# Start-up of a two-layernorm attention and FFN kernel: tile-wise first block, earlier exactness flag for H1, and a deeper late weight-staging ring

A Trainium2 kernel in raw Bass, reviewed for correctness before it was run.

## The reference

~~~python
import numpy as np
import jax
import jax.numpy as jnp
def _softmax(x, axis=-1):
    return jax.nn.softmax(x, axis=axis)
def _gelu(x):
    return jax.nn.gelu(x, approximate=True)
def _silu(x):
    return jax.nn.silu(x)
def _sigmoid(x):
    return jax.nn.sigmoid(x)
def _layernorm(x, axis=-1, eps=1e-05):
    m = jnp.mean(x, axis=axis, keepdims=True)
    v = jnp.var(x, axis=axis, keepdims=True)
    return (x - m) / jnp.sqrt(v + eps)
def _scatter_add(tgt, idx, src, axis=0):
    return tgt.at[idx].add(src)
def _segment_sum(src, seg, n):
    return jax.ops.segment_sum(src, seg, n)
kernel_name = 'mk_seq_postln_d1_jaxref_r4_1a40e1'
def setup_inputs(seed: int=0):
    np.random.seed(seed)
    _w = jnp.asarray
    def _L0_attn_setup():
        import jax, jax.numpy as jnp
        import numpy as np
        import math
        B, N, E, D = (4, 2048, 256, 64)
        key = jax.random.key(seed)
        kx, kq, kk, kv, ko = jax.random.split(key, 5)
        x = jax.random.normal(kx, (B, N, E), dtype=jnp.float32)
        wq = jnp.sign(jax.random.normal(kq, (D, E), dtype=jnp.float32)) / math.sqrt(E)
        wk = jnp.sign(jax.random.normal(kk, (D, E), dtype=jnp.float32)) / math.sqrt(E)
        wv = jnp.sign(jax.random.normal(kv, (D, E), dtype=jnp.float32)) / math.sqrt(E)
        wo = jnp.sign(jax.random.normal(ko, (E, D), dtype=jnp.float32)) / math.sqrt(D)
        return {'x': x, 'wq': wq, 'wk': wk, 'wv': wv, 'wo': wo}
    _L0_attn_in = _L0_attn_setup()
    def _L0_ffn_setup():
        import jax, jax.numpy as jnp
        import numpy as np
        D_IN, D_HID = (256, 1024)
        def _ternary(key, shape):
            return jax.random.randint(key, shape, -1, 2).astype(jnp.float32)
        def _tlin(x, w, s):
            return jnp.einsum('bsi,oi->bso', x, w) * s
        key = jax.random.key(seed)
        ks = jax.random.split(key, 12)
        inv = lambda fan: 1.0 / np.sqrt(fan).astype(np.float32)
        return {'x': jax.random.normal(ks[0], (4, 512, D_IN), dtype=jnp.float32), 'w1_w': _ternary(ks[1], (D_HID, D_IN)), 'w1_s': jax.random.uniform(ks[2], (D_HID,), dtype=jnp.float32) * inv(D_IN), 'w2_w': _ternary(ks[3], (D_HID, D_IN)), 'w2_s': jax.random.uniform(ks[4], (D_HID,), dtype=jnp.float32) * inv(D_IN), 'h1_w': _ternary(ks[5], (D_HID, D_HID)), 'h1_s': jax.random.uniform(ks[6], (D_HID,), dtype=jnp.float32) * inv(D_HID), 'h2_w': _ternary(ks[7], (D_HID, D_HID)), 'h2_s': jax.random.uniform(ks[8], (D_HID,), dtype=jnp.float32) * inv(D_HID), 'w3_w': _ternary(ks[9], (D_IN, D_HID)), 'w3_s': jax.random.uniform(ks[10], (D_IN,), dtype=jnp.float32) * inv(D_HID)}
    _L0_ffn_in = _L0_ffn_setup()
    _d = {'L0_attn_x': _L0_attn_in['x'], 'L0_attn_wq': _L0_attn_in['wq'], 'L0_attn_wk': _L0_attn_in['wk'], 'L0_attn_wv': _L0_attn_in['wv'], 'L0_attn_wo': _L0_attn_in['wo'], 'L0_ffn_w1_w': _L0_ffn_in['w1_w'], 'L0_ffn_w1_s': _L0_ffn_in['w1_s'], 'L0_ffn_w2_w': _L0_ffn_in['w2_w'], 'L0_ffn_w2_s': _L0_ffn_in['w2_s'], 'L0_ffn_h1_w': _L0_ffn_in['h1_w'], 'L0_ffn_h1_s': _L0_ffn_in['h1_s'], 'L0_ffn_h2_w': _L0_ffn_in['h2_w'], 'L0_ffn_h2_s': _L0_ffn_in['h2_s'], 'L0_ffn_w3_w': _L0_ffn_in['w3_w'], 'L0_ffn_w3_s': _L0_ffn_in['w3_s']}
    _x0 = _d['L0_attn_x']
    _d['L0_attn_x'] = jax.random.normal(jax.random.fold_in(jax.random.key(seed), 1), (1, 4096, 256), dtype=_x0.dtype)
    del _x0
    return _d
def reference(L0_attn_x, L0_attn_wq, L0_attn_wk, L0_attn_wv, L0_attn_wo, L0_ffn_w1_w, L0_ffn_w1_s, L0_ffn_w2_w, L0_ffn_w2_s, L0_ffn_h1_w, L0_ffn_h1_s, L0_ffn_h2_w, L0_ffn_h2_s, L0_ffn_w3_w, L0_ffn_w3_s):
    def _L0_attn_ref(x, wq, wk, wv, wo):
        import jax, jax.numpy as jnp
        import numpy as np
        import math
        B, N, E, D = (4, 2048, 256, 64)
        Q = jnp.einsum('bne,de->bnd', x, wq)
        K = jnp.einsum('bne,de->bnd', x, wk)
        V = jnp.einsum('bne,de->bnd', x, wv)
        energy = jnp.einsum('bnd,bne->bde', K, V)
        context = jnp.einsum('bnd,bde->bne', Q, energy)
        context = context * jnp.asarray(math.sqrt(3.0 / D), dtype=context.dtype)
        out = jnp.einsum('bnd,ed->bne', context, wo)
        return out
    def _L0_ffn_ref(x, w1_w, w1_s, w2_w, w2_s, h1_w, h1_s, h2_w, h2_s, w3_w, w3_s):
        import jax, jax.numpy as jnp
        import numpy as np
        D_IN, D_HID = (256, 1024)
        def _ternary(key, shape):
            return jax.random.randint(key, shape, -1, 2).astype(jnp.float32)
        def _tlin(x, w, s):
            return jnp.einsum('bsi,oi->bso', x, w) * s
        h = jax.nn.silu(_tlin(x, w1_w, w1_s)) * _tlin(x, w2_w, w2_s)
        h = jax.nn.gelu(_tlin(h, h1_w, h1_s), approximate=False)
        h = jax.nn.gelu(_tlin(h, h2_w, h2_s), approximate=False)
        return _tlin(h, w3_w, w3_s)
    x = L0_attn_x
    x = _layernorm(x + _L0_attn_ref(x, L0_attn_wq, L0_attn_wk, L0_attn_wv, L0_attn_wo), axis=-1)
    x = _layernorm(x + _L0_ffn_ref(x, L0_ffn_w1_w, L0_ffn_w1_s, L0_ffn_w2_w, L0_ffn_w2_s, L0_ffn_h1_w, L0_ffn_h1_s, L0_ffn_h2_w, L0_ffn_h2_s, L0_ffn_w3_w, L0_ffn_w3_s), axis=-1)
    return x
_drawn_inputs = setup_inputs
def setup_inputs(seed=0):
    import zlib
    import numpy as np
    out = dict(_drawn_inputs(seed))
    spreads = {}
    factors = {'L0_ffn_w1_w': 8.0,
     'L0_ffn_w1_s': 8.0,
     'L0_ffn_w2_w': 8.0,
     'L0_ffn_w2_s': 8.0,
     'L0_ffn_h1_w': 8.0,
     'L0_ffn_h1_s': 8.0,
     'L0_ffn_h2_w': 8.0,
     'L0_ffn_h2_s': 8.0,
     'L0_ffn_w3_w': 8.0,
     'L0_ffn_w3_s': 8.0}
    for name, (base, spread) in spreads.items():
        noise = np.random.default_rng([zlib.crc32(name.encode()), seed]).standard_normal(out[name].shape)
        drawn = base * np.exp(spread * noise) if base else spread * noise
        out[name] = jnp.asarray(drawn.astype(out[name].dtype))
    for name, factor in factors.items():
        out[name] = (out[name] * factor).astype(out[name].dtype)
    return out
~~~

## The kernel before

This version passed the check below.

~~~python
import math
import concourse.bass as bass
from concourse import mybir
from contextlib import ExitStack
P = 128
TOK, E, D, HID = 4096, 256, 64, 1024
BLK = 512
NB = TOK // BLK
NCST = 4
TPB = BLK // P
EC = E // P
HC = HID // P
EPS = 1e-5
CTX_SCALE = math.sqrt(3.0 / D)
W1_AT, W2_AT = 0, EC * HID
H1_AT = 2 * EC * HID
H2_AT = H1_AT + HC * HID
W3_AT = H2_AT + HC * HID
W_COLS = W3_AT + HC * E
WCH = 1024
NCH = W_COLS // WCH
CH_L1, CH_H1, CH_H2, CH_W3 = 4, 12, 20, 22
EARLY = CH_H1
STAGES = 8
LATE = 2
RING = 4
TILES = 4 * HC
NG = 3
SPLITS = 3 * HC
FLAG2_AFTER = 6
TR_AFTER = 5
def build(nc, xT_in, xr_in, wkv_src, wq_in, wo_in, w1_in, w2_in, h1_in, h2_in, w3_in, sc_in, s3_in, out):
    f32, f32r, i32 = mybir.dt.float32, mybir.dt.float32r, mybir.dt.int32
    ALU, ACT, AX = mybir.AluOpType, mybir.ActivationFunctionType, mybir.AxisListType
    ctx = ExitStack()
    with ctx:
        def sb(name, shape, dt=f32):
            return ctx.enter_context(nc.sbuf_tensor(name, shape, dt))
        def sem(name):
            return ctx.enter_context(nc.semaphore(name))
        W = sb("W", [P, W_COLS], f32r)
        with nc.sbuf_tensor("stage", [P, STAGES, WCH], f32) as stage:
            pass
        hid = [None, sb("hid1", [P, 2, HC, BLK], f32r)]
        hid[0] = sb("hid0", [P, 2, HC, BLK], f32r)
        x1T = sb("x1T", [P, 2, EC, BLK], f32r)
        xbuf = sb("xbuf", [P, 4, TPB * E])
        late = sb("late", [P, LATE, WCH])
        sg = sb("sg", [P, 2, BLK])
        g = sb("g", [P, NG, BLK])
        scaled = sb("scaled", [P, TPB, E])
        M = sb("M", [P, EC, E])
        T1 = sb("T1", [D, E])
        ET = sb("ET", [D, D])
        wkv = sb("wkv", [P, EC, 2 * D])
        wq = sb("wq", [D, E])
        wo = sb("wo", [D, E])
        s3b = sb("s3b", [P, E])
        sc = sb("sc", [P, 4, HC])
        ident = sb("ident", [P, P])
        ones = sb("ones", [P, 1])
        nhalf = sb("nhalf", [P, TPB])
        eps = sb("eps", [P, TPB])
        st = [sb(f"st{i}", [P, TPB, 6]) for i in range(2)]
        mv = [sb(f"mv{i}", [P, TPB, 2]) for i in range(2)]
        ve = [sb(f"ve{i}", [P, TPB]) for i in range(2)]
        rstd = [sb(f"rstd{i}", [P, TPB]) for i in range(2)]
        lowf = sb("lowf", [P, 4])
        flag = sb("flag", [1, 4], i32)
        acc = ctx.enter_context(nc.psum_tensor("acc", [P, RING, BLK], f32))
        rows = ctx.enter_context(nc.psum_tensor("rows", [P, TPB, E], f32))
        trp = ctx.enter_context(nc.psum_tensor("trp", [P, EC, BLK], f32))
        kv = [scaled[:, 0:2, :].rearrange("p a e -> p (a e)"), scaled[:, 2:4, :].rearrange("p a e -> p (a e)")]
        wkv_in = sem("wkv_in")
        cst_in = sem("cst_in")
        made = sem("made")
        xf_in = [sem(f"xf_in{i}") for i in range(4)]
        staged = [sem(f"staged{i}") for i in range(STAGES)]
        staged_late = [sem(f"staged_late{i}") for i in range(LATE)]
        w_in = [sem(f"w_in{i}") for i in range(STAGES)]
        w_in_late = [sem(f"w_in_late{i}") for i in range(LATE)]
        kv_ready, kv_out = sem("kv_ready"), sem("kv_out")
        et_ready, et_out = sem("et_ready"), sem("et_out")
        t1_ready, t1_out = sem("t1_ready"), sem("t1_out")
        m_ready, m_out = sem("m_ready"), sem("m_out")
        fold_done, lowf_done = sem("fold_done"), sem("lowf_done")
        flagsum, flag_done = sem("flagsum"), sem("flag_done")
        tile_ready = sem("tile_ready")
        silu_done = sem("silu_done")
        h_made = sem("h_made")
        hi_done = sem("hi_done")
        split_done = sem("split_done")
        op_ready, w3_ready, tr_ready = sem("op_ready"), sem("w3_ready"), sem("tr_ready")
        w3_used = sem("w3_used")
        trhi_done, trlo_done = sem("trhi_done"), sem("trlo_done")
        sum_done = [sem(f"sum_done{i}") for i in range(2)]
        stats_done = [sem(f"stats_done{i}") for i in range(2)]
        aggr_done = [sem(f"aggr_done{i}") for i in range(2)]
        ve_done = [sem(f"ve_done{i}") for i in range(2)]
        rstd_done = [sem(f"rstd_done{i}") for i in range(2)]
        norm_done = [sem(f"norm_done{i}") for i in range(2)]
        stored = sem("stored")
        last_hi_done = sem("last_hi_done")
        tail_scaled, tail_sum, tail_stats, tail_aggr = sem("tail_scaled"), sem("tail_sum"), sem("tail_stats"), sem("tail_aggr")
        tail_ve, tail_rstd_done, tail_done = sem("tail_ve"), sem("tail_rstd_done"), sem("tail_done")
        weight_of = ([(w1_in, c) for c in range(EC)] + [(w2_in, c) for c in range(EC)]
                     + [(h1_in, k) for k in range(HC)] + [(h2_in, k) for k in range(HC)]
                     + [(w3_in, c) for c in range(HC * E // WCH)])
        def slot_of(i):
            if i < EARLY:
                k = i % STAGES
                return stage[:, k, :], i // STAGES, staged[k], w_in[k]
            k = (i - EARLY) % LATE
            return late[:, k, :], (i - EARLY) // LATE, staged_late[k], w_in_late[k]
        def chunk_landed(eng, i):
            _, before, _, landed = slot_of(i)
            eng.wait_ge(landed, 16 * (before + 1))
        block = ctx.enter_context(nc.Block())
        @block.sync
        def _(sp):
            sp.dma_start(wkv[:, :, :], wkv_src).then_inc(wkv_in, 16)
            def load(i):
                slot, before, arrived, landed = slot_of(i)
                if before:
                    sp.wait_ge(landed, 16 * before)
                src, c = weight_of[i]
                sp.dma_start(slot, src[:, c * WCH:(c + 1) * WCH]).then_inc(arrived, 16)
            def settle(i):
                slot, before, arrived, landed = slot_of(i)
                sp.wait_ge(arrived, 16 * (before + 1))
                sp.dma_start(W[:, i * WCH:(i + 1) * WCH].bitcast(f32), slot).then_inc(landed, 16)
            sp.wait_ge(xf_in[3], 16)
            load(0)
            load(1)
            for dst, src in ((wo[:, :], wo_in), (wq[:, :], wq_in), (sc[:, :, :], sc_in), (s3b[:, :], s3_in.partition_broadcast(P))):
                sp.dma_start(dst, src).then_inc(cst_in, 16)
            sp.wait_ge(xf_in[1], 16 * 2)
            settle(0)
            load(2)
            sp.wait_ge(xf_in[3], 16 * 2)
            load(3)
            for i in range(1, CH_L1):
                settle(i)
            for i in range(CH_L1, STAGES):
                load(i)
            for i in range(CH_L1, NCH):
                settle(i)
                ahead = CH_L1 if i < EARLY - CH_L1 else LATE
                if i == EARLY - CH_L1:
                    load(EARLY)
                    load(EARLY + 1)
                elif i + ahead < NCH and not EARLY - CH_L1 < i < EARLY:
                    load(i + ahead)
            def turn(b, par, more):
                nxt = 1 - par
                if more:
                    sp.wait_ge(op_ready, b)
                    sp.dma_start(xbuf[:, nxt, :], xT_in[:, bass.ds((b + 1) * TPB * E, TPB * E)]).then_inc(xf_in[nxt], 16)
                sp.wait_ge(norm_done[1], b)
                sp.dma_start(out[:, bass.ds((b - 1) * TPB * E, TPB * E)], xbuf[:, 2 + nxt, :]).then_inc(stored, 16)
                if more:
                    sp.wait_ge(stored, b * 16)
                    sp.dma_start(xbuf[:, 2 + nxt, :], xr_in[:, bass.ds((b + 1) * TPB * E, TPB * E)]).then_inc(xf_in[2 + nxt], 16)
            with sp.Fori(0, (NB - 2) // 2) as i:
                turn(i * 2 + 1, 1, True)
                turn(i * 2 + 2, 0, True)
            turn(NB - 1, 1, False)
            for q in range(TPB):
                sp.wait_ge(tail_done, q + 1)
                at = (NB - 1) * TPB * E + q * E
                sp.dma_start(out[:, at:at + E], xbuf[:, 3, q * E:(q + 1) * E]).then_inc(stored, 16)
            sp.wait_ge(stored, (NB - 1 + TPB) * 16)
        @block.gpsimd
        def _(pool):
            nc.gpsimd.memset(ident[:, :], 0.0).then_inc(made, 1)
            pool.wait_ge(made, 1)
            nc.gpsimd.affine_select(out=ident[:, :], in_=ident[:, :], compare_op=ALU.not_equal, fill=1.0, base=0,
                                    pattern=[[-1, P]], channel_multiplier=1).then_inc(made, 1)
            nc.gpsimd.memset(ones[:, :], 1.0).then_inc(made, 1)
            nc.gpsimd.memset(nhalf[:, :], -0.5).then_inc(made, 1)
            nc.gpsimd.memset(eps[:, :], EPS).then_inc(made, 1)
            pool.wait_ge(made, 5)
            def inverse_deviation(ln, n):
                pool.wait_ge(aggr_done[ln], n)
                nc.gpsimd.tensor_tensor(ve[ln][:, :], mv[ln][:, :, 1], eps[:, :], ALU.add).then_inc(ve_done[ln], 1)
                pool.wait_ge(ve_done[ln], n)
                nc.gpsimd.tensor_tensor(rstd[ln][:, :], ve[ln][:, :], nhalf[:, :], ALU.pow).then_inc(rstd_done[ln], 1)
            inverse_deviation(0, 1)
            for j in range(HC):
                pool.wait_ge(hi_done, j + 1)
                nc.gpsimd.tensor_tensor(hid[0][:, 1, j, :], g[:, j % NG, :], hid[0][:, 0, j, :].bitcast(f32),
                                        ALU.subtract).then_inc(split_done, 1)
            inverse_deviation(0, 2)
            with pool.Fori(0, NB - 2) as i:
                inverse_deviation(1, i + 1)
                inverse_deviation(0, i + 3)
            inverse_deviation(1, NB - 1)
            for q in range(TPB):
                pool.wait_ge(tail_aggr, q + 1)
                nc.gpsimd.tensor_tensor(ve[1][:, q:q + 1], mv[1][:, q, 1:2], eps[:, 0:1], ALU.add).then_inc(tail_ve, 1)
                pool.wait_ge(tail_ve, q + 1)
                nc.gpsimd.tensor_tensor(rstd[1][:, q:q + 1], ve[1][:, q:q + 1], nhalf[:, 0:1], ALU.pow).then_inc(tail_rstd_done, 1)
        @block.scalar
        def _(act):
            for f in range(NB):
                if f >= 4:
                    act.wait_ge(kv_ready, f - 3)
                act.dma_start(xbuf[:, f % 4, :], xT_in[:, f * TPB * E:(f + 1) * TPB * E]).then_inc(xf_in[f % 4], 16)
            for b in range(2):
                act.wait_ge(kv_ready, 5 + b)
                act.dma_start(xbuf[:, b, :], xT_in[:, b * TPB * E:(b + 1) * TPB * E]).then_inc(xf_in[b], 16)
            for b in range(2):
                act.wait_ge(kv_ready, 7 + b)
                act.dma_start(xbuf[:, 2 + b, :], xr_in[:, b * TPB * E:(b + 1) * TPB * E]).then_inc(xf_in[2 + b], 16)
            def hi_of_transposed(b):
                act.wait_ge(tr_ready, b + 1)
                for c in range(EC):
                    nc.scalar.copy(x1T[:, 0, c, :], trp[:, c, :]).then_inc(trhi_done, 1)
            def gated(b, par):
                dst = hid[par]
                for j in range(HC + 1):
                    if j < HC:
                        act.wait_ge(tile_ready, b * TILES + (2 * j + 1))
                        if j >= 2:
                            act.wait_ge(h_made, b * HC + (j - 1))
                        nc.scalar.activation(sg[:, j % 2, :], acc[:, (2 * j) % RING, :], ACT.Silu,
                                             scale=sc[:, 0, j:j + 1]).then_inc(silu_done, 1)
                    if j >= 1:
                        act.wait_ge(h_made, b * HC + j)
                        nc.scalar.copy(dst[:, 0, j - 1, :], g[:, (j - 1) % NG, :]).then_inc(hi_done, 1)
            def hidden(b, layer, dst, between=None):
                for j in range(HC):
                    n = layer * HC + j
                    t = (layer + 1) * HC + j
                    act.wait_ge(tile_ready, b * TILES + (t + 1))
                    act.wait_ge(split_done, b * SPLITS + (n - NG + 1))
                    src = acc[:, t % RING, :]
                    whole = nc.scalar.activation(g[:, n % NG, :], src, ACT.Gelu, scale=sc[:, 1 + layer, j:j + 1])
                    if n == SPLITS - 1:
                        whole.then_inc(hi_done, 1)
                    else:
                        nc.scalar.activation(dst[:, 0, j, :], src, ACT.Gelu, scale=sc[:, 1 + layer, j:j + 1]).then_inc(hi_done, 1)
                    if between and j == TR_AFTER + 1:
                        between()
            def turn(b, par, more):
                gated(b, par)
                hidden(b, 1, hid[1 - par])
                hidden(b, 2, hid[par], (lambda: hi_of_transposed(b + 1)) if more else None)
            act.wait_ge(made, 5)
            nc.scalar.activation(sg[:, 0, 0:1], ones[:, :], ACT.Silu)
            act.wait_ge(cst_in, 16 * NCST)
            hi_of_transposed(0)
            turn(0, 0, True)
            with act.Fori(0, (NB - 2) // 2) as i:
                turn(i * 2 + 1, 1, True)
                turn(i * 2 + 2, 0, True)
            turn(NB - 1, 1, False)
        @block.vector
        def _(dve):
            bits = scaled[:, :, :].rearrange("p t e -> p (t e)").bitcast(i32)
            folds = [0]
            def folded(instruction):
                folds[0] += 1
                instruction.then_inc(fold_done, 1)
                dve.wait_ge(fold_done, folds[0])
            def fold(first, i):
                if i > first:
                    chunk_landed(dve, i - 1)
                    chunk_landed(dve, i)
                    w = [W[:, k * WCH:(k + 1) * WCH].bitcast(i32) for k in (i - 1, i)]
                    folded(nc.vector.tensor_tensor(bits, w[0] if i == first + 1 else bits, w[1], ALU.bitwise_or))
            def low_bits(s):
                folded(nc.vector.tensor_scalar(bits, bits, 0xFFF, None, ALU.bitwise_and))
                nc.vector.tensor_reduce(lowf[:, s:s + 1], bits, AX.X, ALU.max).then_inc(lowf_done, 1)
            def flag_out(s):
                dve.wait_ge(flagsum, s + 1)
                nc.vector.tensor_scalar(flag[:, s:s + 1], rows[0:1, 0, s:s + 1], 0.0, None, ALU.is_gt).then_inc(flag_done, 1)
            for f in range(NB):
                dve.wait_ge(kv_ready, f + 1)
                if f >= 2:
                    dve.wait_ge(et_ready, f - 1)
                nc.vector.tensor_copy(kv[f % 2], acc[:, f % 2, :]).then_inc(kv_out, 1)
            dve.wait_ge(et_ready, NB)
            nc.vector.tensor_copy(ET[:, :], acc[0:D, 2, 0:D]).then_inc(et_out, 1)
            dve.wait_ge(t1_ready, 1)
            nc.vector.tensor_scalar(T1[:, :], acc[0:D, 3, 0:E], CTX_SCALE, None, ALU.mult).then_inc(t1_out, 1)
            dve.wait_ge(m_ready, 1)
            nc.vector.tensor_copy(M[:, :, :], rows[:, 0:4:2, :]).then_inc(m_out, 1)
            def stats(ln, n, par):
                y = xbuf[:, 2 + par, :].rearrange("p (t e) -> p t e", e=E)
                dve.wait_ge(sum_done[ln], n)
                for q in range(TPB):
                    last = nc.vector.bn_stats(st[ln][:, q, :], y[:, q, :])
                last.then_inc(stats_done[ln], 1)
                dve.wait_ge(cst_in, 16 * NCST)
                dve.wait_ge(stats_done[ln], n)
                for q in range(TPB):
                    last = nc.vector.bn_aggr(mv[ln][:, q, :], st[ln][:, q, :])
                last.then_inc(aggr_done[ln], 1)
            def normalise(ln, n, par):
                y = xbuf[:, 2 + par, :].rearrange("p (t e) -> p t e", e=E)
                dve.wait_ge(rstd_done[ln], n)
                for q in range(TPB):
                    last = nc.vector.tensor_scalar(y[:, q, :], y[:, q, :], mv[ln][:, q, 0:1], rstd[ln][:, q:q + 1],
                                                   ALU.subtract, ALU.mult)
                last.then_inc(norm_done[ln], 1)
            def residual1(b, par, loads, banks):
                dve.wait_ge(op_ready, b + 1)
                dve.wait_ge(xf_in[2 + par], loads * 16)
                nc.vector.tensor_tensor(xbuf[:, 2 + par, :], banks,
                                        xbuf[:, 2 + par, :], ALU.add).then_inc(sum_done[0], 1)
            def residual2(b, par):
                dve.wait_ge(w3_ready, b + 1)
                nc.vector.tensor_tensor(scaled[:, :, :], rows[:, :, :],
                                        s3b[:, :].unsqueeze(1).broadcast_to([P, TPB, E]), ALU.mult).then_inc(w3_used, 1)
                dve.wait_ge(w3_used, b + 1)
                nc.vector.tensor_tensor(xbuf[:, 2 + par, :], scaled[:, :, :].rearrange("p t e -> p (t e)"),
                                        xbuf[:, 2 + par, :], ALU.add).then_inc(sum_done[1], 1)
            def lo_of_transposed(b):
                for c in range(EC):
                    dve.wait_ge(trhi_done, b * EC + (c + 1))
                    nc.vector.tensor_tensor(x1T[:, 1, c, :], trp[:, c, :], x1T[:, 0, c, :].bitcast(f32),
                                            ALU.subtract).then_inc(trlo_done, 1)
            def lo_part(b, n, dst, j):
                dve.wait_ge(hi_done, b * SPLITS + (n + 1))
                nc.vector.tensor_tensor(dst[:, 1, j, :], g[:, n % NG, :], dst[:, 0, j, :].bitcast(f32),
                                        ALU.subtract).then_inc(split_done, 1)
            row_banks = rows[:, :, :].rearrange("p t e -> p (t e)")
            spare_banks = acc[:, 2:4, :].rearrange("p a n -> p (a n)")
            def gated(b, par, first):
                for j in range(HC + 1):
                    if j < HC:
                        dve.wait_ge(silu_done, b * HC + (j + 1))
                        dve.wait_ge(tile_ready, b * TILES + (2 * j + 2))
                        if j >= NG or not first:
                            dve.wait_ge(split_done, b * SPLITS + (j - NG + 1))
                        nc.vector.scalar_tensor_tensor(g[:, j % NG, :], acc[:, (2 * j + 1) % RING, :], sc[:, 1, j:j + 1],
                                                       sg[:, j % 2, :], ALU.mult, ALU.mult).then_inc(h_made, 1)
                    if j >= 1:
                        if not first:
                            lo_part(b, j - 1, hid[par], j - 1)
                    if first and j < HC:
                        fold(CH_L1, CH_L1 + j)
            def turn(b, par, loads, more, first=False):
                nxt = 1 - par
                gated(b, par, first)
                if first:
                    low_bits(1)
                    flag_out(1)
                    stats(0, 2, 1)
                else:
                    residual2(b - 1, nxt)
                    stats(1, b, nxt)
                for j in range(HC):
                    lo_part(b, HC + j, hid[nxt], j)
                    if j == 0 and not first:
                        normalise(1, b, nxt)
                    if j == 0 and first:
                        normalise(0, 2, 1)
                    if first:
                        for k in ((0, 1), (2,), (3,), (4,), (5, 6), (7,), (), ())[j]:
                            fold(CH_H1, CH_H1 + k)
                        if j == FLAG2_AFTER - 1:
                            low_bits(2)
                        if j == FLAG2_AFTER:
                            flag_out(2)
                if more and not first:
                    residual1(b + 1, nxt, loads, row_banks)
                    stats(0, b + 2, nxt)
                for j in range(HC):
                    if j == HC - 1:
                        dve.wait_ge(hi_done, b * SPLITS + SPLITS)
                        nc.vector.tensor_copy(hid[par][:, 0, j, :], g[:, (SPLITS - 1) % NG, :]).then_inc(last_hi_done, 1)
                        dve.wait_ge(last_hi_done, b + 1)
                    lo_part(b, 2 * HC + j, hid[par], j)
                    if j == 0 and more and not first:
                        normalise(0, b + 2, nxt)
                    if first and j == 2:
                        fold(CH_H2, CH_H2 + 1)
                        low_bits(3)
                    if first and j == TR_AFTER:
                        flag_out(3)
                    if j == TR_AFTER + 1 and more:
                        lo_of_transposed(b + 1)
            for i in range(CH_L1):
                fold(0, i)
            residual1(0, 0, 2 + 1, row_banks)
            stats(0, 1, 0)
            low_bits(0)
            normalise(0, 1, 0)
            flag_out(0)
            residual1(1, 1, 2 + 1, spare_banks)
            lo_of_transposed(0)
            turn(0, 0, 0, True, first=True)
            with dve.Fori(0, (NB - 2) // 2) as i:
                turn(i * 2 + 1, 1, i + 4, True)
                turn(i * 2 + 2, 0, i + 4, True)
            turn(NB - 1, 1, 0, False)
            y = xbuf[:, 3, :].rearrange("p (t e) -> p t e", e=E)
            def tail_normalise(q):
                dve.wait_ge(tail_rstd_done, q + 1)
                nc.vector.tensor_scalar(y[:, q, :], y[:, q, :], mv[1][:, q, 0:1], rstd[1][:, q:q + 1],
                                        ALU.subtract, ALU.mult).then_inc(tail_done, 1)
            for q in range(TPB):
                dve.wait_ge(w3_ready, NB + q)
                nc.vector.tensor_tensor(scaled[:, q, :], acc[:, q, 0:E], s3b[:, :], ALU.mult).then_inc(tail_scaled, 1)
                dve.wait_ge(tail_scaled, q + 1)
                nc.vector.tensor_tensor(y[:, q, :], scaled[:, q, :], y[:, q, :], ALU.add).then_inc(tail_sum, 1)
                dve.wait_ge(tail_sum, q + 1)
                nc.vector.bn_stats(st[1][:, q, :], y[:, q, :]).then_inc(tail_stats, 1)
                dve.wait_ge(tail_stats, q + 1)
                nc.vector.bn_aggr(mv[1][:, q, :], st[1][:, q, :]).then_inc(tail_aggr, 1)
                if q >= 1:
                    tail_normalise(q - 1)
            tail_normalise(TPB - 1)
        @block.tensor
        def _(pe):
            def kv_products(f):
                pe.wait_ge(xf_in[f % 4], 16 * (f // 4 + 1))
                if f >= 2:
                    pe.wait_ge(kv_out, f - 1)
                xt = xbuf[:, f % 4, :].rearrange("p (c t n) -> p c t n", c=EC, t=TPB)
                for q in range(TPB):
                    for c in range(EC):
                        last = nc.tensor.matmul(acc[:, f % 2, q * P:(q + 1) * P], xt[:, c, q, :], wkv[:, c, :],
                                                start=c == 0, stop=c == EC - 1)
                last.then_inc(kv_ready, 1)
            def energy(f):
                pe.wait_ge(kv_out, f + 1)
                for q in range(TPB):
                    k, v = kv[f % 2][:, q * P:q * P + D], kv[f % 2][:, q * P + D:(q + 1) * P]
                    last = nc.tensor.matmul(acc[0:D, 2, 0:D], v, k, start=(f == 0 and q == 0),
                                            stop=(f == NB - 1 and q == TPB - 1))
                last.then_inc(et_ready, 1)
            pe.wait_ge(wkv_in, 16)
            kv_products(0)
            for f in range(NB):
                if f + 1 < NB:
                    kv_products(f + 1)
                energy(f)
            pe.wait_ge(cst_in, 16 * NCST)
            pe.wait_ge(et_out, 1)
            nc.tensor.matmul(acc[0:D, 3, 0:E], ET[:, :], wo[:, :], start=True, stop=True).then_inc(t1_ready, 1)
            pe.wait_ge(t1_out, 1)
            for c in range(EC):
                last = nc.tensor.matmul(rows[:, 2 * c, :], wq[:, c * P:(c + 1) * P], T1[:, :], start=True, stop=True)
            last.then_inc(m_ready, 1)
            pe.wait_ge(m_out, 1)
            spare = acc[:, 2:4, :].rearrange("p a (t e) -> p (a t) e", e=E)
            def attention_out(b, par, loads, to):
                pe.wait_ge(xf_in[par], loads * 16)
                xt = xbuf[:, par, :].rearrange("p (c t n) -> p c t n", c=EC, t=TPB)
                for q in range(TPB):
                    for c in range(EC):
                        last = nc.tensor.matmul(to[:, q, :], xt[:, c, q, :], M[:, c, :], start=c == 0, stop=c == EC - 1)
                last.then_inc(op_ready, 1)
            def transposes(b, par):
                pe.wait_ge(norm_done[0], b + 1)
                y = xbuf[:, 2 + par, :].rearrange("p (t e) -> p t e", e=E)
                for c in range(EC):
                    for q in range(TPB):
                        last = nc.tensor.transpose(trp[:, c, q * P:(q + 1) * P], y[:, q, c * P:(c + 1) * P], ident[:, :])
                last.then_inc(tr_ready, 1)
            def flag_sum(s):
                pe.wait_ge(lowf_done, s + 1)
                nc.tensor.matmul(rows[0:1, 0, s:s + 1], lowf[:, s:s + 1], ones[:, :], start=True, stop=True).then_inc(flagsum, 1)
            inexact = [None] * 4
            def load_flag(s):
                pe.wait_ge(flag_done, s + 1)
                inexact[s] = pe.value_load(flag[0:1, s:s + 1], min_val=0, max_val=1)
            def either(s, stage_of):
                with pe.If(inexact[s] == 0):
                    stage_of(lambda ap: ap)
                with pe.Else():
                    stage_of(lambda ap: ap.bitcast(f32))
            def tile_free(b, t, after_previous):
                u = t - RING
                if u < 0:
                    if after_previous:
                        pe.wait_ge(hi_done, (b - 1) * SPLITS + (u + TILES - HC + 1))
                elif u < 2 * HC:
                    pe.wait_ge(silu_done if u % 2 == 0 else h_made, b * HC + (u // 2 + 1))
                else:
                    pe.wait_ge(hi_done, b * SPLITS + (u - HC + 1))
            def stage_l1(b, par, view, after_previous):
                for t in range(2 * HC):
                    j, at = t // 2, (W1_AT, W2_AT)[t % 2]
                    tile_free(b, t, after_previous)
                    for c in range(EC):
                        w = view(W[:, at + c * HID + j * P:at + c * HID + (j + 1) * P])
                        for part in range(2):
                            last = nc.tensor.matmul(acc[:, t % RING, :], w, view(x1T[:, part, c, :]),
                                                    start=c == 0 and part == 0, stop=c == EC - 1 and part == 1)
                    last.then_inc(tile_ready, 1)
            def stage_hidden(b, layer, src, view, js, between=None):
                at = (H1_AT, H2_AT)[layer - 1]
                for j in js:
                    t = (layer + 1) * HC + j
                    tile_free(b, t, True)
                    for k in range(HC):
                        if j == 0:
                            pe.wait_ge(split_done, b * SPLITS + ((layer - 1) * HC + k + 1))
                        w = view(W[:, at + k * HID + j * P:at + k * HID + (j + 1) * P])
                        for part in range(2):
                            last = nc.tensor.matmul(acc[:, t % RING, :], w, view(src[:, part, k, :]),
                                                    start=k == 0 and part == 0, stop=k == HC - 1 and part == 1)
                    last.then_inc(tile_ready, 1)
            def stage_w3(b, src, view):
                for q0 in range(TPB // 2):
                    for k in range(HC):
                        if q0 == 0:
                            pe.wait_ge(split_done, b * SPLITS + (2 * HC + k + 1))
                        w = view(W[:, W3_AT + k * E:W3_AT + (k + 1) * E])
                        for q in (q0, q0 + 2):
                            for part in range(2):
                                last = nc.tensor.matmul(rows[:, q, :], view(src[:, part, k, q * P:(q + 1) * P]), w,
                                                        start=k == 0 and part == 0, stop=k == HC - 1 and part == 1)
                last.then_inc(w3_ready, 1)
            def last_w3(view):
                b, src = NB - 1, hid[1]
                for tiles in ((0, 1), (2,), (3,)):
                    for q in tiles:
                        pe.wait_ge(hi_done, b * SPLITS + (2 * HC + RING + q + 1))
                    for k in range(HC):
                        pe.wait_ge(split_done, b * SPLITS + (2 * HC + k + 1))
                        w = view(W[:, W3_AT + k * E:W3_AT + (k + 1) * E])
                        for q in tiles:
                            for part in range(2):
                                last = nc.tensor.matmul(acc[:, q, 0:E], view(src[:, part, k, q * P:(q + 1) * P]), w,
                                                        start=k == 0 and part == 0, stop=k == HC - 1 and part == 1)
                            if k == HC - 1:
                                last.then_inc(w3_ready, 1)
            def down(b, par):
                pe.wait_ge(sum_done[0], b + 2)
                either(3, lambda view: stage_w3(b, hid[par], view))
            def turn(b, par, loads, more, first=False):
                nxt = 1 - par
                pe.wait_ge(trlo_done, (b + 1) * EC)
                if first:
                    pe.wait_ge(sum_done[0], 2)
                either(0, lambda view: stage_l1(b, par, view, not first))
                if first:
                    flag_sum(1)
                    load_flag(1)
                    for i in range(CH_L1, CH_H1):
                        chunk_landed(pe, i)
                else:
                    down(b - 1, nxt)
                cut = FLAG2_AFTER + 1 if first else HC
                either(1, lambda view: stage_hidden(b, 1, hid[par], view, range(cut)))
                if first:
                    flag_sum(2)
                    either(1, lambda view: stage_hidden(b, 1, hid[par], view, range(cut, HC)))
                    load_flag(2)
                    for i in range(CH_H1, CH_H2):
                        chunk_landed(pe, i)
                elif more:
                    pe.wait_ge(w3_used, b)
                    attention_out(b + 1, nxt, loads, rows)
                cut = TR_AFTER + 1
                either(2, lambda view: stage_hidden(b, 2, hid[nxt], view, range(cut)))
                if first:
                    flag_sum(3)
                if more:
                    transposes(b + 1, nxt)
                either(2, lambda view: stage_hidden(b, 2, hid[nxt], view, range(cut, HC)))
                if first:
                    load_flag(3)
                    for i in range(CH_H2, CH_W3):
                        chunk_landed(pe, i)
            pe.wait_ge(made, 5)
            attention_out(0, 0, 2 + 1, rows)
            attention_out(1, 1, 2 + 1, spare)
            flag_sum(0)
            transposes(0, 0)
            load_flag(0)
            for i in range(CH_L1):
                chunk_landed(pe, i)
            turn(0, 0, 0, True, first=True)
            with pe.Fori(0, (NB - 2) // 2) as i:
                turn(i * 2 + 1, 1, i + 4, True)
                turn(i * 2 + 2, 0, i + 4, True)
            turn(NB - 1, 1, 0, False)
            either(3, last_w3)
def kernel(**inputs):
    import numpy as np
    import concourse.bacc as bacc
    from concourse.bass_utils import run_bass_kernel_spmd
    def get(name):
        return np.asarray(inputs["L0_" + name])
    x = get("attn_x").reshape(P, NB, TPB, E)
    arrays = {
        "xT": x.reshape(P, NB, TPB, EC, P).transpose(4, 1, 3, 2, 0).reshape(P, TOK * EC),
        "x_rows": x.reshape(P, NB * TPB * E),
        "wkv": np.concatenate([get("attn_wk"), get("attn_wv")], 0).T.reshape(EC, P, 2 * D).transpose(1, 0, 2),
        "wq": get("attn_wq"),
        "woT": get("attn_wo").T,
        "w1T": get("ffn_w1_w").T.reshape(EC, P, HID).transpose(1, 0, 2).reshape(P, EC * HID),
        "w2T": get("ffn_w2_w").T.reshape(EC, P, HID).transpose(1, 0, 2).reshape(P, EC * HID),
        "h1T": get("ffn_h1_w").T.reshape(HC, P, HID).transpose(1, 0, 2).reshape(P, HC * HID),
        "h2T": get("ffn_h2_w").T.reshape(HC, P, HID).transpose(1, 0, 2).reshape(P, HC * HID),
        "w3T": get("ffn_w3_w").T.reshape(HC, P, E).transpose(1, 0, 2).reshape(P, HC * E),
        "scales": np.stack([get("ffn_" + n).reshape(HC, P) for n in ("w1_s", "w2_s", "h1_s", "h2_s")]).transpose(2, 0, 1),
        "s3": get("ffn_w3_s"),
    }
    arrays = {n: np.ascontiguousarray(a) for n, a in arrays.items()}
    nc = bacc.Bacc("TRN2", target_bir_lowering=False, num_devices=1)
    args = [nc.dram_tensor("in_" + n, a.shape, mybir.dt.from_np(a.dtype), kind="ExternalInput").ap() for n, a in arrays.items()]
    out = nc.dram_tensor("out", (P, NB * TPB * E), mybir.dt.float32, kind="ExternalOutput").ap()
    build(nc, *args, out)
    r = run_bass_kernel_spmd(nc, [{"in_" + n: a for n, a in arrays.items()}], core_ids=[0])
    return r.results[0]["out"].reshape(1, TOK, E)
~~~

## The change

The change shortens the time before the first FFN block runs. Block 0's attention output goes to four separate PSUM banks, so residual add and statistics pipeline with it per 128-token tile; after the one `rstd_done[0]` wait, normalise and transpose pipeline per tile too. Late weight chunks are staged through four slots, two of them `xbuf[:, 0]` and `xbuf[:, 1]`, which are free once both early attention outputs exist. The H1 exactness flag is computed inside the first gated stage, so `load_flag(1)` no longer waits for it after that stage.

~~~diff
--- before.py
+++ after.py
@@ -21,13 +21,14 @@
 NCH = W_COLS // WCH
 CH_L1, CH_H1, CH_H2, CH_W3 = 4, 12, 20, 22
 EARLY = CH_H1
 STAGES = 8
-LATE = 2
+LATE = 4
 RING = 4
 TILES = 4 * HC
 NG = 3
 SPLITS = 3 * HC
+FLAG1_AFTER = 5
 FLAG2_AFTER = 6
 TR_AFTER = 5
 def build(nc, xT_in, xr_in, wkv_src, wq_in, wo_in, w1_in, w2_in, h1_in, h2_in, w3_in, sc_in, s3_in, out):
     f32, f32r, i32 = mybir.dt.float32, mybir.dt.float32r, mybir.dt.int32
@@ -44,9 +45,9 @@
         hid = [None, sb("hid1", [P, 2, HC, BLK], f32r)]
         hid[0] = sb("hid0", [P, 2, HC, BLK], f32r)
         x1T = sb("x1T", [P, 2, EC, BLK], f32r)
         xbuf = sb("xbuf", [P, 4, TPB * E])
-        late = sb("late", [P, LATE, WCH])
+        late = sb("late", [P, LATE // 2, WCH])
         sg = sb("sg", [P, 2, BLK])
         g = sb("g", [P, NG, BLK])
         scaled = sb("scaled", [P, TPB, E])
         M = sb("M", [P, EC, E])
@@ -99,8 +100,10 @@
         ve_done = [sem(f"ve_done{i}") for i in range(2)]
         rstd_done = [sem(f"rstd_done{i}") for i in range(2)]
         norm_done = [sem(f"norm_done{i}") for i in range(2)]
         stored = sem("stored")
+        op_tile, norm_tile = sem("op_tile"), sem("norm_tile")
+        head_sum, head_stats = sem("head_sum"), sem("head_stats")
         last_hi_done = sem("last_hi_done")
         tail_scaled, tail_sum, tail_stats, tail_aggr = sem("tail_scaled"), sem("tail_sum"), sem("tail_stats"), sem("tail_aggr")
         tail_ve, tail_rstd_done, tail_done = sem("tail_ve"), sem("tail_rstd_done"), sem("tail_done")
         weight_of = ([(w1_in, c) for c in range(EC)] + [(w2_in, c) for c in range(EC)]
@@ -110,12 +113,15 @@
             if i < EARLY:
                 k = i % STAGES
                 return stage[:, k, :], i // STAGES, staged[k], w_in[k]
             k = (i - EARLY) % LATE
-            return late[:, k, :], (i - EARLY) // LATE, staged_late[k], w_in_late[k]
+            slot = late[:, k, :] if k < LATE // 2 else xbuf[:, k - LATE // 2, :]
+            return slot, (i - EARLY) // LATE, staged_late[k], w_in_late[k]
         def chunk_landed(eng, i):
             _, before, _, landed = slot_of(i)
             eng.wait_ge(landed, 16 * (before + 1))
+        def flag_at(s):
+            return acc[0:1, 0, 0:1] if s == 0 else rows[0:1, 0, s:s + 1]
         block = ctx.enter_context(nc.Block())
         @block.sync
         def _(sp):
             sp.dma_start(wkv[:, :, :], wkv_src).then_inc(wkv_in, 16)
@@ -140,18 +146,20 @@
             sp.wait_ge(xf_in[3], 16 * 2)
             load(3)
             for i in range(1, CH_L1):
                 settle(i)
-            for i in range(CH_L1, STAGES):
+            loaded = 2 * CH_L1
+            for i in range(CH_L1, loaded):
                 load(i)
             for i in range(CH_L1, NCH):
                 settle(i)
-                ahead = CH_L1 if i < EARLY - CH_L1 else LATE
-                if i == EARLY - CH_L1:
-                    load(EARLY)
-                    load(EARLY + 1)
-                elif i + ahead < NCH and not EARLY - CH_L1 < i < EARLY:
-                    load(i + ahead)
+                while loaded < min(i + (5 if i + 4 < EARLY else 4), NCH):
+                    if loaded == EARLY + LATE // 2:
+                        sp.wait_ge(op_ready, 2)
+                    load(loaded)
+                    loaded += 1
+            for i in range(NCH - LATE, NCH):
+                chunk_landed(sp, i)
             def turn(b, par, more):
                 nxt = 1 - par
                 if more:
                     sp.wait_ge(op_ready, b)
@@ -273,9 +281,9 @@
                 folded(nc.vector.tensor_scalar(bits, bits, 0xFFF, None, ALU.bitwise_and))
                 nc.vector.tensor_reduce(lowf[:, s:s + 1], bits, AX.X, ALU.max).then_inc(lowf_done, 1)
             def flag_out(s):
                 dve.wait_ge(flagsum, s + 1)
-                nc.vector.tensor_scalar(flag[:, s:s + 1], rows[0:1, 0, s:s + 1], 0.0, None, ALU.is_gt).then_inc(flag_done, 1)
+                nc.vector.tensor_scalar(flag[:, s:s + 1], flag_at(s), 0.0, None, ALU.is_gt).then_inc(flag_done, 1)
             for f in range(NB):
                 dve.wait_ge(kv_ready, f + 1)
                 if f >= 2:
                     dve.wait_ge(et_ready, f - 1)
@@ -325,9 +333,8 @@
                 dve.wait_ge(hi_done, b * SPLITS + (n + 1))
                 nc.vector.tensor_tensor(dst[:, 1, j, :], g[:, n % NG, :], dst[:, 0, j, :].bitcast(f32),
                                         ALU.subtract).then_inc(split_done, 1)
             row_banks = rows[:, :, :].rearrange("p t e -> p (t e)")
-            spare_banks = acc[:, 2:4, :].rearrange("p a n -> p (a n)")
             def gated(b, par, first):
                 for j in range(HC + 1):
                     if j < HC:
                         dve.wait_ge(silu_done, b * HC + (j + 1))
@@ -338,16 +345,18 @@
                                                        sg[:, j % 2, :], ALU.mult, ALU.mult).then_inc(h_made, 1)
                     if j >= 1:
                         if not first:
                             lo_part(b, j - 1, hid[par], j - 1)
-                    if first and j < HC:
-                        fold(CH_L1, CH_L1 + j)
+                    if first:
+                        if j <= FLAG1_AFTER:
+                            fold(CH_L1, CH_L1 + j + 2)
+                        if j == FLAG1_AFTER:
+                            low_bits(1)
+                            flag_out(1)
             def turn(b, par, loads, more, first=False):
                 nxt = 1 - par
                 gated(b, par, first)
                 if first:
-                    low_bits(1)
-                    flag_out(1)
                     stats(0, 2, 1)
                 else:
                     residual2(b - 1, nxt)
                     stats(1, b, nxt)
@@ -357,9 +366,9 @@
                         normalise(1, b, nxt)
                     if j == 0 and first:
                         normalise(0, 2, 1)
                     if first:
-                        for k in ((0, 1), (2,), (3,), (4,), (5, 6), (7,), (), ())[j]:
+                        for k in ((0, 1), (2,), (3, 4), (5, 6), (7,), (), (), ())[j]:
                             fold(CH_H1, CH_H1 + k)
                         if j == FLAG2_AFTER - 1:
                             low_bits(2)
                         if j == FLAG2_AFTER:
@@ -383,15 +392,28 @@
                     if j == TR_AFTER + 1 and more:
                         lo_of_transposed(b + 1)
             for i in range(CH_L1):
                 fold(0, i)
-            residual1(0, 0, 2 + 1, row_banks)
-            stats(0, 1, 0)
+            y = xbuf[:, 2, :].rearrange("p (t e) -> p t e", e=E)
+            dve.wait_ge(xf_in[2], 16 * 3)
+            for q in range(TPB):
+                dve.wait_ge(*((op_tile, q + 1) if q < TPB - 1 else (op_ready, 1)))
+                nc.vector.tensor_tensor(y[:, q, :], acc[:, q, 0:E], y[:, q, :],
+                                        ALU.add).then_inc(head_sum if q < TPB - 1 else sum_done[0], 1)
+                dve.wait_ge(*((head_sum, q + 1) if q < TPB - 1 else (sum_done[0], 1)))
+                nc.vector.bn_stats(st[0][:, q, :], y[:, q, :]).then_inc(head_stats, 1)
+                dve.wait_ge(head_stats, q + 1)
+                aggr = nc.vector.bn_aggr(mv[0][:, q, :], st[0][:, q, :])
+            aggr.then_inc(aggr_done[0], 1)
             low_bits(0)
-            normalise(0, 1, 0)
+            dve.wait_ge(rstd_done[0], 1)
+            for q in range(TPB):
+                nc.vector.tensor_scalar(y[:, q, :], y[:, q, :], mv[0][:, q, 0:1], rstd[0][:, q:q + 1],
+                                        ALU.subtract, ALU.mult).then_inc(norm_tile if q < TPB - 1 else norm_done[0], 1)
             flag_out(0)
-            residual1(1, 1, 2 + 1, spare_banks)
+            residual1(1, 1, 2 + 1, row_banks)
             lo_of_transposed(0)
+            fold(CH_L1, CH_L1 + 1)
             turn(0, 0, 0, True, first=True)
             with dve.Fori(0, (NB - 2) // 2) as i:
                 turn(i * 2 + 1, 1, i + 4, True)
                 turn(i * 2 + 2, 0, i + 4, True)
@@ -445,26 +467,30 @@
             for c in range(EC):
                 last = nc.tensor.matmul(rows[:, 2 * c, :], wq[:, c * P:(c + 1) * P], T1[:, :], start=True, stop=True)
             last.then_inc(m_ready, 1)
             pe.wait_ge(m_out, 1)
-            spare = acc[:, 2:4, :].rearrange("p a (t e) -> p (a t) e", e=E)
-            def attention_out(b, par, loads, to):
+            def attention_out(b, par, loads, to, tilewise=False):
                 pe.wait_ge(xf_in[par], loads * 16)
                 xt = xbuf[:, par, :].rearrange("p (c t n) -> p c t n", c=EC, t=TPB)
                 for q in range(TPB):
                     for c in range(EC):
                         last = nc.tensor.matmul(to[:, q, :], xt[:, c, q, :], M[:, c, :], start=c == 0, stop=c == EC - 1)
+                    if tilewise and q < TPB - 1:
+                        last.then_inc(op_tile, 1)
                 last.then_inc(op_ready, 1)
-            def transposes(b, par):
-                pe.wait_ge(norm_done[0], b + 1)
+            def transposes(b, par, tilewise=False):
+                if not tilewise:
+                    pe.wait_ge(norm_done[0], b + 1)
                 y = xbuf[:, 2 + par, :].rearrange("p (t e) -> p t e", e=E)
-                for c in range(EC):
-                    for q in range(TPB):
+                for q in range(TPB):
+                    if tilewise:
+                        pe.wait_ge(*((norm_tile, q + 1) if q < TPB - 1 else (norm_done[0], 1)))
+                    for c in range(EC):
                         last = nc.tensor.transpose(trp[:, c, q * P:(q + 1) * P], y[:, q, c * P:(c + 1) * P], ident[:, :])
                 last.then_inc(tr_ready, 1)
             def flag_sum(s):
                 pe.wait_ge(lowf_done, s + 1)
-                nc.tensor.matmul(rows[0:1, 0, s:s + 1], lowf[:, s:s + 1], ones[:, :], start=True, stop=True).then_inc(flagsum, 1)
+                nc.tensor.matmul(flag_at(s), lowf[:, s:s + 1], ones[:, :], start=True, stop=True).then_inc(flagsum, 1)
             inexact = [None] * 4
             def load_flag(s):
                 pe.wait_ge(flag_done, s + 1)
                 inexact[s] = pe.value_load(flag[0:1, s:s + 1], min_val=0, max_val=1)
@@ -481,10 +507,10 @@
                 elif u < 2 * HC:
                     pe.wait_ge(silu_done if u % 2 == 0 else h_made, b * HC + (u // 2 + 1))
                 else:
                     pe.wait_ge(hi_done, b * SPLITS + (u - HC + 1))
-            def stage_l1(b, par, view, after_previous):
-                for t in range(2 * HC):
+            def stage_l1(b, par, view, after_previous, ts):
+                for t in ts:
                     j, at = t // 2, (W1_AT, W2_AT)[t % 2]
                     tile_free(b, t, after_previous)
                     for c in range(EC):
                         w = view(W[:, at + c * HID + j * P:at + c * HID + (j + 1) * P])
@@ -535,13 +561,14 @@
                 either(3, lambda view: stage_w3(b, hid[par], view))
             def turn(b, par, loads, more, first=False):
                 nxt = 1 - par
                 pe.wait_ge(trlo_done, (b + 1) * EC)
+                cut = 2 * (FLAG1_AFTER + 1) if first else 2 * HC
+                either(0, lambda view: stage_l1(b, par, view, not first, range(cut)))
                 if first:
                     pe.wait_ge(sum_done[0], 2)
-                either(0, lambda view: stage_l1(b, par, view, not first))
-                if first:
                     flag_sum(1)
+                    either(0, lambda view: stage_l1(b, par, view, False, range(cut, 2 * HC)))
                     load_flag(1)
                     for i in range(CH_L1, CH_H1):
                         chunk_landed(pe, i)
                 else:
@@ -568,12 +595,12 @@
                     load_flag(3)
                     for i in range(CH_H2, CH_W3):
                         chunk_landed(pe, i)
             pe.wait_ge(made, 5)
-            attention_out(0, 0, 2 + 1, rows)
-            attention_out(1, 1, 2 + 1, spare)
+            attention_out(0, 0, 2 + 1, acc[:, :, 0:E], tilewise=True)
+            attention_out(1, 1, 2 + 1, rows)
             flag_sum(0)
-            transposes(0, 0)
+            transposes(0, 0, tilewise=True)
             load_flag(0)
             for i in range(CH_L1):
                 chunk_landed(pe, i)
             turn(0, 0, 0, True, first=True)
~~~

## The check

The check is the build for the chip, then a run in the instruction-level simulator with its race detector on. The run must end, and the outputs must be finite and agree with the reference within bounds. The ways it can end:

A. it passes
B. a data race: two accesses to the same memory (SBUF, PSUM or DRAM) that nothing orders, a PSUM bank conflict among them
C. a semaphore race: a wait that different increments can meet, or an increment or clear that is not ordered with a wait and can change what the wait sees
D. deadlock or hang: instructions wait on each other for ever, whether the build finds the cycle, the simulator stops, or the run times out
E. NaN or inf turns up in an output or on the way
F. wrong values: finite, but they differ from the reference by more than the check allows
G. a read of memory that was never written or still holds another tile's data, or an access out of bounds
H. the build refuses the kernel: no space, an operand or instruction that the hardware rules do not allow, or a check of the builder such as low-precision accumulation
I. the chip stops the program with an error

## The review, before the run

**Late staging ring.** NCH is 22 and EARLY is 12, so chunks 12..21 use slots 0,1,2,3,0,1,2,3,0,1.
- The loads run 8 at i=4 through 11 at i=7, 12 at i=9, 13 at i=10, 14 at i=11, and 21 at i=18. Every `settle(i)` follows its `load(i)`.
- Slots 2 and 3 are `xbuf[:, 0]` and `xbuf[:, 1]`. PE reads them last in the first two `attention_out` calls, and `sp.wait_ge(op_ready, 2)` precedes load 14.
- The block-2 and block-3 xT loads follow `chunk_landed(sp, i)` for chunks 18..21, which wait for 32, 32, 48 and 48. This is safe.
- `op_ready` 2 does not depend on any late chunk, so there is no cycle.

**`stage` over `hid1`.** PE still waits for chunks 4..11 before layer 1, and ACT writes `hid1` only after `tile_ready`. This is safe.

**PSUM.**
- Block 0's attention output uses `acc[:, q, 0:E]`, one bank per tile. DVE reads bank q after `op_tile` q+1, or after `op_ready` 1 for the last tile, while PE is in another bank.
- `flag_at(0)` in acc bank 0 is written after `lowf_done` 1, which follows all four head reads. `load_flag(0)` orders its read before `stage_l1`.
- `rows` is read by `residual1(1, ...)` and then rewritten by `flag_sum(1)` behind `pe.wait_ge(sum_done[0], 2)`.
- Swapping the transpose loops only alternates the `trp` banks, and nothing accumulates there. These are safe.

**H1 flag inside `gated`.** `fold(CH_L1, CH_L1 + 1)` plus j=0..5 covers chunks 4..11. At j=5 DVE waits for `flagsum` 2. PE needs tiles 0..11 first, and tile 11 asks only for `h_made` 4, which DVE has already passed. There is no cycle.

**`cst_in` for the first `sc` read on DVE.** The head dropped this wait, but `t1_ready` and `silu_done` carry the order. This is safe.

**Layernorm counters.** These deserve the least trust. The head block replaces `residual1(0, ...)`, `stats(0, 1, 0)` and `normalise(0, 1, 0)`, so it must leave every shared counter where those calls left it.
- `sum_done[0]`: the q=3 add increments it to 1, and `residual1(1)` takes it to 2. Correct.
- `aggr_done[0]`: `aggr.then_inc(aggr_done[0], 1)` makes it 1. Correct.
- `rstd_done[0]`: Pool makes it 1. Correct.
- `norm_done[0]`: the q=3 normalise makes it 1. Correct.
- `stats_done[0]`: the old `stats(0, 1, 0)` made it 1. The head's `bn_stats` calls do `.then_inc(head_stats, 1)` instead, so it stays 0.

The next user is `stats(0, 2, 1)` in `turn(0, ..., first=True)`, and the body of `stats` is unchanged. Its last `bn_stats` does `last.then_inc(stats_done[ln], 1)`, which brings `stats_done[0]` from 0 to 1. DVE then executes `dve.wait_ge(stats_done[ln], n)` with n=2. The only instruction that increments this semaphore is in `stats` itself, and its next call lies behind this wait in DVE's own stream. DVE stops for ever.

The other engines then stop:
- Pool finishes its eight splits and waits in `inverse_deviation(0, 2)` for `aggr_done[0]` 2.
- ACT reaches hidden n=11, which needs `split_done` 9, but Pool supplied only 8 and the ninth is DVE's `lo_part`.
- PE finishes layer-1 tiles j=0..6 and waits in `flag_sum(2)` for `lowf_done` 3.
- SP waits for `norm_done[1]` 1 in its first turn.

No output block has been stored by then. Nothing found above would be reported earlier: banks, DMA slots and the new semaphores are ordered up to this point. The kernel uses about 79 semaphores and SBUF use is unchanged.

Chances: A 3%, B 2%, C 1%, D 91%, E 0%, F 1%, G 1%, H 1%, I 0%.

Forecast: D

## The result

The version deadlocked.

~~~text
DeadlockException: Deadlock detected!
simulate(): machine quiescent with 22 timeline(s) still parked — deadlock:
  core 0 I-1096: parked on SemWait { wait: SyncWait { sync_type: semaphore, id: 156, ant_name: Some("stats_done0"), wait_mode: sem_ge_imm, wait_value: Some(2), wait_reg: None }, receive_overhead_ns: 7 }
  core 0 I-1097: parked on DeviceAcquire { device: Engine { engine: DVE, component: WAIT_STAGE }, role: OTHER, parts: DeviceParts { mask: 65535, mode: 0 } }
  core 0 I-1098: parked on DeviceAcquire { device: Engine { engine: DVE, component: WAIT_STAGE }, role: OTHER, parts: DeviceParts { mask: 65535, mode: 0 } }
  core 0 I-1099: parked on DeviceAcquire { device: Engine { engine: DVE, component: WAIT_STAGE }, role: OTHER, parts: DeviceParts { mask: 65535, mode: 0 } }
  core 0 I-1101: parked on DeviceAcquire { device: Engine { engine: DVE, component: WAIT_STAGE }, role: OTHER, parts: DeviceParts { mask: 65535, mode: 0 } }
  core 0 I-1103: parked on DeviceAcquire { device: Engine { engine: DVE, component: WAIT_STAGE }, role: OTHER, parts: DeviceParts { mask: 65535, mode: 0 } }
  core 0 I-1104: parked on DeviceAcquire { device: Engine { engine: DVE, component: WAIT_STAGE }, role: OTHER, parts: DeviceParts { mask: 65535, mode: 0 } }
  core 0 I-1105: parked on DeviceAcquire { device: Engine { engine: DVE, component: WAIT_STAGE }, role: OTHER, parts: DeviceParts { mask: 65535, mode: 0 } }
  core 0 I-1106: parked on DeviceAcquire { device: Engine { engine: DVE, component: WAIT_STAGE }, role: OTHER, parts: DeviceParts { mask: 65535, mode: 0 } }
  core 0 I-239: parked on SemWait { wait: SyncWait { sync_type: semaphore, id: 158, ant_name: Some("aggr_done0"), wait_mode: sem_ge_imm, wait_value: Some(2), wait_reg: None }, receive_overhead_ns: 35 }
  core 0 I-2410: parked on DeviceAcquire { device: Engine { engine: PE, component: WAIT_STAGE }, role: OTHER, parts: DeviceParts { mask: 65535, mode: 0 } }
  core 0 I-2410: parked on SemWait { wait: SyncWait { sync_type: semaphore, id: 140, ant_name: Some("lowf_done"), wait_mode: sem_ge_imm, wait_value: Some(3), wait_reg: None }, receive_overhead_ns: 29 }
  core 0 I-2412: parked on DeviceAcquire { device: Engine { engine: PE, component: WAIT_STAGE }, role: OTHER, parts: DeviceParts { mask: 65535, mode: 0 } }
  core 0 I-241: parked on DeviceAcquire { device: Engine { engine: Pool, component: WAIT_STAGE }, role: OTHER, parts: DeviceParts { mask: 65535, mode: 0 } }
  core 0 I-243: parked on DeviceAcquire { device: Engine { engine: Pool, component: WAIT_STAGE }, role: OTHER, parts: DeviceParts { mask: 65535, mode: 0 } }
[cut]
~~~

## The repair

A later version passed the same check. Against the failing version:

~~~diff
--- before.py
+++ after.py
@@ -400,8 +400,8 @@
                 nc.vector.tensor_tensor(y[:, q, :], acc[:, q, 0:E], y[:, q, :],
                                         ALU.add).then_inc(head_sum if q < TPB - 1 else sum_done[0], 1)
                 dve.wait_ge(*((head_sum, q + 1) if q < TPB - 1 else (sum_done[0], 1)))
-                nc.vector.bn_stats(st[0][:, q, :], y[:, q, :]).then_inc(head_stats, 1)
-                dve.wait_ge(head_stats, q + 1)
+                nc.vector.bn_stats(st[0][:, q, :], y[:, q, :]).then_inc(head_stats if q < TPB - 1 else stats_done[0], 1)
+                dve.wait_ge(*((head_stats, q + 1) if q < TPB - 1 else (stats_done[0], 1)))
                 aggr = nc.vector.bn_aggr(mv[0][:, q, :], st[0][:, q, :])
             aggr.then_inc(aggr_done[0], 1)
             low_bits(0)
~~~

## Why

**The fault.** `stats_done[0]` is a running count that must rise by one for each first-layernorm block. Before the change, block 0 went through `stats(0, 1, 0)`, whose `last.then_inc(stats_done[ln], 1)` took the count to 1. The change replaced that call with an inline per-tile loop in which every `bn_stats` signals a new semaphore:

`nc.vector.bn_stats(st[0][:, q, :], y[:, q, :]).then_inc(head_stats, 1)`

The new loop is consistent within itself, since four increments meet waits for 1, 2, 3 and 4. It leaves `stats_done[0]` at 0. The other shared counters do reach 1: `sum_done[0]` and `norm_done[0]` on q=3, and `aggr_done[0]` after the loop. Pool then raises `rstd_done[0]` to 1.

**Order of events on DVE.** In code order DVE runs the head loop, `low_bits(0)`, the normalise, `flag_out(0)`, `residual1(1, 1, 2 + 1, row_banks)`, `lo_of_transposed(0)` and one fold. It then enters `turn(0, 0, 0, True, first=True)`, and after `gated` it calls `stats(0, 2, 1)`. The fourth `bn_stats` there raises `stats_done[0]` from 0 to 1, and the next lines end in `dve.wait_ge(stats_done[ln], n)` with n=2. Every further increment of `stats_done[0]` lies in later `stats(0, ...)` calls, behind this wait in the same stream. The missing increment therefore has no holder on any engine. The tool reports this as `stats_done0` with `wait_value: Some(2)`, and the other printed DVE entries are queued behind it at the wait stage.

**The followers.**
- Pool waits for `aggr_done0` at 2. That is `inverse_deviation(0, 2)`, after its eight splits. The producer is the `bn_aggr` that follows the stuck DVE wait.
- PE waits for `lowf_done` at 3. That is `flag_sum(2)`, since it waits for `s + 1`. The producer is `low_bits(2)`, which DVE reaches only at j=5 of the hidden loop after `stats(0, 2, 1)`.

The `Fori` loops of DVE, PE and Pool are never reached.

**The repair.** Both changed lines are needed. The first sends the q=3 `bn_stats` to `stats_done[0]`, so block 0 leaves the count at 1 and `stats(0, 2, 1)` brings it to 2. Later calls wait for `b + 2`, which again matches one increment per block. The second moves the q=3 wait along with the increment. Without it DVE would wait for `head_stats` 4 when only three increments remain, and would stop in the head loop instead (counted from the code, not run).

The repair is a cure: it restores the missing increment and weakens no wait. Each tile's `bn_aggr` still follows the completion of its own `bn_stats`. The repair leaves the late ring, the bank layout, the moved H1 flag and the transpose order alone, and that version passed, so none of them caused this stop.

**Not settled.** The message counts 22 parked timelines, but the printed part ends before any ACT or SP entry. Where those two engines stood rests on the code alone.

## On a chip

A chip should hang too, because no instruction that can still run raises `stats_done[0]` to 2. The Trainium skill's page on debugging hangs lists an unsatisfiable set of semaphore waits as a cause of kernel hangs. Nothing was run on a chip here.

## The review in hindsight

The review was right, and the deciding step was its test that the inline head "must leave every shared counter where those calls left it". It then listed the five counters one by one and found "so it stays 0" for `stats_done[0]`. Its predicted DVE, Pool and PE waits, with the values 2, 2 and 3, all appear in the printed message. Its ACT and SP positions cannot be compared with the cut text.

One gap is real. The claim that "the new semaphores are ordered up to this point" came without counts for `head_sum` and `norm_tile`, and with only the waits for `op_tile`. Each of the three gets three increments and waits for 1 to 3, with the shared counter taking q=3. Writing that pattern out would also have shown `head_stats` as the odd one, with four increments and no handover to its shared counter.

## What to carry to other kernels

When a call to a shared helper is replaced by a specialised inline copy, list every semaphore the helper raised and check that the copy leaves each one that a later wait still counts on at the same count. A later user that waits for an absolute count can stop for ever if one increment is missing, even when the copy's own new semaphores balance. Where a per-tile sequence hands its last tile to the shared counter, move the increment and its matching wait together.
